# Ordering of the tensor engine's early uses of PSUM bank 0 around the graph-convolution weight transpose in a four-layer GNN kernel

A Trainium2 kernel in raw Bass, reviewed for correctness before it was run.

## The reference

~~~python
import numpy as np
import jax
import jax.numpy as jnp
def _softmax(x, axis=-1):
    return jax.nn.softmax(x, axis=axis)
def _gelu(x):
    return jax.nn.gelu(x, approximate=True)
def _silu(x):
    return jax.nn.silu(x)
def _sigmoid(x):
    return jax.nn.sigmoid(x)
def _layernorm(x, axis=-1, eps=1e-05):
    m = jnp.mean(x, axis=axis, keepdims=True)
    v = jnp.var(x, axis=axis, keepdims=True)
    return (x - m) / jnp.sqrt(v + eps)
def _scatter_add(tgt, idx, src, axis=0):
    return tgt.at[idx].add(src)
def _segment_sum(src, seg, n):
    return jax.ops.segment_sum(src, seg, n)
kernel_name = 'mk_gnn_resnorm_d4_gnn_r8_ded740'
def setup_inputs(seed: int=0):
    np.random.seed(seed)
    _w = jnp.asarray
    def _rec_inputs():
        import jax
        import jax.numpy as jnp
        _gk = jax.random.key(seed)
        x = -0.0003713 + 1 * jax.random.normal(jax.random.fold_in(_gk, 1), (6250, 128), jnp.float32)
        src = jax.random.randint(jax.random.fold_in(_gk, 2), (100000,), 0, 6250, jnp.int32)
        dst = jax.random.randint(jax.random.fold_in(_gk, 3), (100000,), 0, 6250, jnp.int32)
        _o = jnp.argsort(dst, stable=True)
        src = src[_o]
        dst = dst[_o]
        edge_attr_128 = -8.16379e-05 + 0.999858 * jax.random.normal(jax.random.fold_in(_gk, 11), (100000, 128), jnp.float32)
        edge_attr_64 = -5.16925e-05 + 1.00005 * jax.random.normal(jax.random.fold_in(_gk, 12), (100000, 64), jnp.float32)
        return (x, src, dst, edge_attr_128, edge_attr_64)
    x, src, dst, edge_attr_128, edge_attr_64 = _rec_inputs()
    def _L0_gnn_setup():
        import jax, jax.numpy as jnp
        import numpy as np
        NEG_SLOPE = 0.2
        key = jax.random.key(seed)
        ks = jax.random.split(key, 10)
        N, E, D, ED = (12500, 200000, 128, 64)
        x = jax.random.normal(ks[0], (N, D), dtype=jnp.float32)
        edge_index = jax.random.randint(ks[1], (2, E), 0, N, dtype=jnp.int32)
        edge_attr = jax.random.normal(ks[2], (E, ED), dtype=jnp.float32)
        s = 1.0 / np.sqrt(D)
        W = jax.random.normal(ks[3], (D, D), dtype=jnp.float32) * s
        att_src = jax.random.normal(ks[4], (D,), dtype=jnp.float32) * s
        att_dst = jax.random.normal(ks[5], (D,), dtype=jnp.float32) * s
        bias = jnp.zeros((D,), dtype=jnp.float32)
        We = jax.random.normal(ks[6], (ED, D), dtype=jnp.float32) / np.sqrt(ED)
        be = jnp.zeros((D,), dtype=jnp.float32)
        return {'x': x, 'edge_index': edge_index, 'edge_attr': edge_attr, 'W': W, 'att_src': att_src, 'att_dst': att_dst, 'bias': bias, 'We': We, 'be': be}
    _L0_gnn_all = _L0_gnn_setup()
    _L0_gnn_in = {k: v for k, v in _L0_gnn_all.items() if k in ('W', 'att_src', 'att_dst', 'bias', 'We', 'be')}
    del _L0_gnn_all
    def _L1_gnn_setup():
        import jax, jax.numpy as jnp
        import numpy as np
        LOG2 = 0.6931471824645996
        def ssp(x):
            return jax.nn.softplus(x) - LOG2
        N, M, F = (6250, 100000, 128)
        key = jax.random.key(seed)
        ks = jax.random.split(key, 12)
        def glorot(k, shape):
            lim = np.sqrt(6.0 / (shape[0] + shape[1])).astype(np.float32)
            return jax.random.uniform(k, shape, jnp.float32, -lim, lim)
        return {'node': jax.random.normal(ks[0], (N, F), jnp.float32), 'edge': jax.random.normal(ks[1], (M, F), jnp.float32), 'edge_index': jax.random.randint(ks[2], (2, M), 0, N, jnp.int32), 'Wn': glorot(ks[3], (F, 128)), 'We1': glorot(ks[4], (F, 128)), 'be1': jnp.zeros((128,), jnp.float32), 'We2': glorot(ks[5], (128, 128)), 'be2': jnp.zeros((128,), jnp.float32), 'W2': glorot(ks[6], (128, 128)), 'b2': jnp.zeros((128,), jnp.float32), 'W3': glorot(ks[7], (128, 128)), 'b3': jnp.zeros((128,), jnp.float32)}
    _L1_gnn_all = _L1_gnn_setup()
    _L1_gnn_in = {k: v for k, v in _L1_gnn_all.items() if k in ('Wn', 'We1', 'be1', 'We2', 'be2', 'W2', 'b2', 'W3', 'b3')}
    del _L1_gnn_all
    def _L2_gnn_setup():
        import jax, jax.numpy as jnp
        import numpy as np
        N_NODES = 12500
        key = jax.random.key(seed)
        k1, k2, k3 = jax.random.split(key, 3)
        x = jax.random.normal(k1, (N_NODES, 128), dtype=jnp.float32)
        edge_index = jax.random.randint(k2, (2, 200000), 0, N_NODES, dtype=jnp.int64)
        W = jax.random.normal(k3, (128, 128), dtype=jnp.float32) * 0.05
        b = jnp.zeros((128,), dtype=jnp.float32)
        return {'x': x, 'edge_index': edge_index, 'W': W, 'b': b}
    _L2_gnn_all = _L2_gnn_setup()
    _L2_gnn_in = {k: v for k, v in _L2_gnn_all.items() if k in ('W', 'b')}
    del _L2_gnn_all
    def _L3_gnn_setup():
        import jax, jax.numpy as jnp
        import numpy as np
        N_NODES = 1250
        N_EDGES = 80000
        D_IN = 128
        D_HID = 128
        key = jax.random.key(seed)
        k_x, k_e, k_w1, k_w2 = jax.random.split(key, 4)
        x = jax.random.normal(k_x, (N_NODES, D_IN), dtype=jnp.float32)
        edge_index = jax.random.randint(k_e, (2, N_EDGES), 0, N_NODES, dtype=jnp.int32)
        s1 = 1.0 / np.sqrt(D_IN)
        s2 = 1.0 / np.sqrt(D_HID)
        W1 = jax.random.normal(k_w1, (D_IN, D_HID), dtype=jnp.float32) * s1
        b1 = jnp.zeros((D_HID,), dtype=jnp.float32)
        W2 = jax.random.normal(k_w2, (D_HID, D_HID), dtype=jnp.float32) * s2
        b2 = jnp.zeros((D_HID,), dtype=jnp.float32)
        return {'x': x, 'edge_index': edge_index, 'W1': W1, 'b1': b1, 'W2': W2, 'b2': b2}
    _L3_gnn_all = _L3_gnn_setup()
    _L3_gnn_in = {k: v for k, v in _L3_gnn_all.items() if k in ('W1', 'b1', 'W2', 'b2')}
    del _L3_gnn_all
    return {'x': x, 'src': src, 'dst': dst, 'edge_attr_128': edge_attr_128, 'edge_attr_64': edge_attr_64, 'L0_gnn_W': _L0_gnn_in['W'], 'L0_gnn_att_src': _L0_gnn_in['att_src'], 'L0_gnn_att_dst': _L0_gnn_in['att_dst'], 'L0_gnn_bias': _L0_gnn_in['bias'], 'L0_gnn_We': _L0_gnn_in['We'], 'L0_gnn_be': _L0_gnn_in['be'], 'L1_gnn_Wn': _L1_gnn_in['Wn'], 'L1_gnn_We1': _L1_gnn_in['We1'], 'L1_gnn_be1': _L1_gnn_in['be1'], 'L1_gnn_We2': _L1_gnn_in['We2'], 'L1_gnn_be2': _L1_gnn_in['be2'], 'L1_gnn_W2': _L1_gnn_in['W2'], 'L1_gnn_b2': _L1_gnn_in['b2'], 'L1_gnn_W3': _L1_gnn_in['W3'], 'L1_gnn_b3': _L1_gnn_in['b3'], 'L2_gnn_W': _L2_gnn_in['W'], 'L2_gnn_b': _L2_gnn_in['b'], 'L3_gnn_W1': _L3_gnn_in['W1'], 'L3_gnn_b1': _L3_gnn_in['b1'], 'L3_gnn_W2': _L3_gnn_in['W2'], 'L3_gnn_b2': _L3_gnn_in['b2']}
def reference(x, src, dst, edge_attr_128, edge_attr_64, L0_gnn_W, L0_gnn_att_src, L0_gnn_att_dst, L0_gnn_bias, L0_gnn_We, L0_gnn_be, L1_gnn_Wn, L1_gnn_We1, L1_gnn_be1, L1_gnn_We2, L1_gnn_be2, L1_gnn_W2, L1_gnn_b2, L1_gnn_W3, L1_gnn_b3, L2_gnn_W, L2_gnn_b, L3_gnn_W1, L3_gnn_b1, L3_gnn_W2, L3_gnn_b2):
    import jax
    import jax.numpy as jnp
    def _L0_gnn_ref(x, edge_index, edge_attr, W, att_src, att_dst, bias, We, be):
        import jax, jax.numpy as jnp
        import numpy as np
        NEG_SLOPE = 0.2
        N = x.shape[0]
        edge_feat = edge_attr @ We + be
        h = x @ W
        loop = jnp.arange(N, dtype=edge_index.dtype)
        src = jnp.concatenate([edge_index[0], loop])
        dst = jnp.concatenate([edge_index[1], loop])
        a_s = h @ att_src
        a_d = h @ att_dst
        e = jax.nn.leaky_relu(a_s[src] + a_d[dst], NEG_SLOPE)
        seg_max = jax.ops.segment_max(e, dst, num_segments=N)
        e = jnp.exp(e - seg_max[dst])
        denom = jax.ops.segment_sum(e, dst, num_segments=N)
        alpha = e / (denom[dst] + 1e-16)
        out = jax.ops.segment_sum(h[src] * alpha[:, None], dst, num_segments=N)
        return out + bias
    def _L1_gnn_ref(node, edge, edge_index, Wn, We1, be1, We2, be2, W2, b2, W3, b3):
        import jax, jax.numpy as jnp
        import numpy as np
        LOG2 = 0.6931471824645996
        def ssp(x):
            return jax.nn.softplus(x) - LOG2
        N = node.shape[0]
        xn = node @ Wn
        f = ssp(edge @ We1 + be1)
        f = f @ We2 + be2
        msg = xn[edge_index[1]] * f
        agg = jax.ops.segment_sum(msg, edge_index[0], num_segments=N)
        h = ssp(agg @ W2 + b2)
        h = h @ W3 + b3
        return node + h
    def _L2_gnn_ref(x, edge_index, W, b):
        import jax, jax.numpy as jnp
        import numpy as np
        N_NODES = 12500
        N = x.shape[0]
        h = x @ W.T
        loops = jnp.arange(N, dtype=edge_index.dtype)
        src = jnp.concatenate([edge_index[0], loops])
        dst = jnp.concatenate([edge_index[1], loops])
        deg = jax.ops.segment_sum(jnp.ones_like(dst, dtype=h.dtype), dst, num_segments=N)
        dinv = jnp.where(deg > 0, jax.lax.rsqrt(deg), 0.0)
        norm = dinv[src] * dinv[dst]
        msgs = h[src] * norm[:, None]
        out = jax.ops.segment_sum(msgs, dst, num_segments=N)
        return out + b
    def _L3_gnn_ref(x, edge_index, W1, b1, W2, b2):
        import jax, jax.numpy as jnp
        import numpy as np
        N_NODES = 1250
        N_EDGES = 80000
        D_IN = 128
        D_HID = 128
        src = edge_index[0]
        dst = edge_index[1]
        msgs = x[src]
        agg = jax.ops.segment_sum(msgs, dst, num_segments=x.shape[0])
        h = agg + x
        h = jax.nn.relu(h @ W1 + b1)
        out = h @ W2 + b2
        return out
    edge_index = jnp.stack([src, dst])
    x = _layernorm(x + _L0_gnn_ref(x, edge_index, edge_attr_64, L0_gnn_W, L0_gnn_att_src, L0_gnn_att_dst, L0_gnn_bias, L0_gnn_We, L0_gnn_be), axis=-1)
    x = _layernorm(x + _L1_gnn_ref(x, edge_attr_128, edge_index, L1_gnn_Wn, L1_gnn_We1, L1_gnn_be1, L1_gnn_We2, L1_gnn_be2, L1_gnn_W2, L1_gnn_b2, L1_gnn_W3, L1_gnn_b3), axis=-1)
    x = _layernorm(x + _L2_gnn_ref(x, edge_index, L2_gnn_W, L2_gnn_b), axis=-1)
    x = _layernorm(x + _L3_gnn_ref(x, edge_index, L3_gnn_W1, L3_gnn_b1, L3_gnn_W2, L3_gnn_b2), axis=-1)
    return x
_drawn_inputs = setup_inputs
def setup_inputs(seed=0):
    import zlib
    import numpy as np
    out = dict(_drawn_inputs(seed))
    spreads = {'L0_gnn_bias': (0.0, 0.1),
     'L0_gnn_be': (0.0, 0.1),
     'L1_gnn_be1': (0.0, 0.1),
     'L1_gnn_be2': (0.0, 0.1),
     'L1_gnn_b2': (0.0, 0.1),
     'L1_gnn_b3': (0.0, 0.1),
     'L2_gnn_b': (0.0, 0.1),
     'L3_gnn_b1': (0.0, 0.417),
     'L3_gnn_b2': (0.0, 0.321)}
    factors = {}
    for name, (base, spread) in spreads.items():
        noise = np.random.default_rng([zlib.crc32(name.encode()), seed]).standard_normal(out[name].shape)
        drawn = base * np.exp(spread * noise) if base else spread * noise
        out[name] = jnp.asarray(drawn.astype(out[name].dtype))
    for name, factor in factors.items():
        out[name] = (out[name] * factor).astype(out[name].dtype)
    return out
~~~

## The kernel before

This version failed with a data race:

~~~text
PsumBankConflict: PSUM bank conflict (core 0): PE WRITE(bank0) and the earlier Activation READ(bank0) both use PSUM bank 0, partitions 0-31, and nothing orders them: the earlier instruction is Activation instruction #50 and engine PE is only synchronized with Activation instructions through #49. Two engines may not access one 2048-byte PSUM bank within the same 32-partition quadrant at the same time, reads included and whether or not their bytes overlap (here partitions 0-127 on Activation and 0-49 on PE): the bank is one single-ported RAM per partition and the hardware does not arbitrate. On trn2 the NEFF runs to completion and NRT reports TRAINIUM_NC_ERROR_TYPE_PSUM_COLLISION (NRT_EXEC_COMPLETED_WITH_ERR, code 1004), a colliding read can return corrupted data and a colliding Activation or DVE write is mostly dropped; measured for every pairing of a PE write, an Activation read or write and a DVE read or write in one block, clean across quadrants and across banks. Order the two with a semaphore wait, or put them on different banks. (neuron-cc's scheduler fences such pairs, in a pass concourse does not run; Tile serializes the accesses to each PSUM bank.)
Prior Instruction I-48340 : ACT TensorCopy wait:S[gcn_w_turned]>=1 out=[dt.float32@gcn_w_set:[[128, 128], [1, 128]]] in=[dt.float32@bank0_set:[[512, 128], [1, 128]]]  update:S[gcn_w_kept]++1
[cut]
~~~

Parts that the change does not touch are left out, as marked.

~~~python
from contextlib import ExitStack
import concourse.bass as bass
from concourse import mybir
F32, BF16, I32, U32 = mybir.dt.float32, mybir.dt.bfloat16, mybir.dt.int32, mybir.dt.uint32
ALU = mybir.AluOpType
ACT = mybir.ActivationFunctionType
AX = mybir.AxisListType
P = 128
N, E, D = 6250, 100000, 128
NB = -(-N // P)
LAST = N - (NB - 1) * P
FULL = (NB - 1) * P
GRP = 4
STEPS = -(-(E // P + 1 + NB - 1) // GRP) * GRP
TICKS = STEPS // GRP
SG = -(-STEPS // P)
SW = SG * P
EW = STEPS * P
LOGN = 17
PLACES = 1 << LOGN
SF = PLACES // P
LOGF = SF.bit_length() - 1
LP = -(-E // SF)
LREST = E - (LP - 1) * SF
NO_NODE = 7000
SRC_BITS, EID_BITS = 13, 17
KEY_BASE = 0x40000000
KEY_MASK = KEY_BASE - 1
PAD_KEY = 0x7F000000
SIGN = 0x80000000
BIG = float(2 ** 100)
LOG2 = 0.6931471824645996
SLOPE = 0.2
EPS = 1e-5
RT = 10
RING = RT * GRP
SPAN = 16 * GRP
ARENA_WORDS = 29900
BAD_SRC = 8000
FT = 3
CHUNKS = -(-E // P)
FTICKS = -(-CHUNKS // GRP)
EC = FTICKS * GRP * P
HR = 6
SETS = [list(range(b, min(b + GRP, NB))) for b in range(0, NB, GRP)]
NS = len(SETS)
TRIOS = [list(range(b, min(b + 3, NB))) for b in range(0, NB, 3)]
# ... lines 48 to 68 left out
PLAN = sort_plan()
# ... lines 70 to 89 left out
def build_program(nc, A, out):
    with ExitStack() as ctx:
        def sb(name, shape, dt=F32):
            return ctx.enter_context(nc.sbuf_tensor(name, shape, dt))
        def dram(name, shape, dt=F32):
            return nc.dram_tensor(name, shape, dt, kind="Internal").ap()
        def sem(name):
            return ctx.enter_context(nc.semaphore(name))
# ... lines 98 to 111 left out
        bank = [ctx.enter_context(nc.psum_tensor(f"bank{i}", [P, 512], F32)) for i in range(8)]
# ... lines 113 to 132 left out
        MATS = ("L0_gnn_W", "L1_gnn_Wn", "L1_gnn_We1", "L1_gnn_We2", "L1_gnn_W2", "L1_gnn_W3",
                "L2_gnn_W", "L3_gnn_W1", "L3_gnn_W2")
        ROWS = ("L0_gnn_att_src", "L0_gnn_att_dst", "L0_gnn_bias", "L1_gnn_be2", "L1_gnn_b3",
                "L2_gnn_b", "L3_gnn_b2")
        COLS = ("L1_gnn_be1", "L1_gnn_b2", "L3_gnn_b1")
# ... lines 138 to 140 left out
        WEIGHTS_IN = 16 * (len(MATS) + len(ROWS) + len(COLS))
# ... lines 142 to 285 left out
        local_row_in = [sem(f"local_row_in{k}") for k in range(3)]
        fold_done, fold_taken, gcn_w_turned, gcn_w_kept = (
            sem(n) for n in ("fold_done", "fold_taken", "gcn_w_turned", "gcn_w_kept"))
        acc_zeroed = sem("acc_zeroed")
        n1_res, n1_mean, n1_std, n1_x, n1_turned, n1_kept, n1_done, n1_rows = (
# ... lines 291 to 301 left out
        IOTAS, CONSTANTS = 5, 6
        LAYERS = {"gat": 0, "cf": 1, "gcn": 2, "gin": 3}
# ... lines 304 to 873 left out
        def scalar(e):
# ... lines 875 to 943 left out
            e.wait_ge(gcn_w_turned, 1)
            e.copy(gcn_w[:, :], bank[0][:, 0:P]).then_inc(gcn_w_kept, 1)
            e.wait_ge(keys_made, 1)
            flag = e.register("unsorted_s").__enter__()
# ... lines 948 to 968 left out
                if t >= SPAN // GRP:
                    e.wait_ge(paired, t - SPAN // GRP + 1)
                e.copy(parts[:, 0, 0, c + 1:c + 1 + GRP], a_dst[:, i:i + GRP]).then_inc(dst_put, 1)
            def gat_weight(t):
                r = t % 4
                weight, edge2 = small["weight"][:, r, :], small["edge2"][:, r, :]
                e.wait_ge(edge_made, t + 1)
                q = own(e.activation(edge2, edge2, ACT.Relu, scale=-1.0))
                e.wait_ge(own.sem, q)
                if t >= 4:
                    e.wait_ge(hot_weighted, t - 3)
                e.activation(weight, edge2, ACT.Exp, scale=-1.0).then_inc(weight_made, 1)
                e.wait_ge(drop_made, t + 1)
                if t >= 4:
                    e.wait_ge(summed, (t - 3) * GRP)
                e.activation(small["scale"][:, r, :], small["drop"][:, r, :], ACT.Exp).then_inc(scale_made, 1)
                e.wait_ge(weight_made, t + 1)
                if t > 1:
                    e.wait_ge(product_done, t - 1)
                for s in range(GRP):
                    ins = e.activation(hot[t % 2][:, s, :], hot_bf[t % HR][:, s, :], ACT.Copy, scale=weight[:, s:s + 1])
                ins.then_inc(hot_weighted, 1)
            def second_list():
                for _ in range(4):
                    yield
                yield from sort_keys(1)
            def softplus(n, wid, m, bk, col, done, free, log_made):
                e.wait_ge(done, n + 1)
                if n > 1:
                    e.wait_ge(free, n - 1)
                q = own(e.activation(m[n % 2][:, 0:wid], bk[:, 0:wid], ACT.Abs, bias=cols[col][:, 0:1]))
                e.wait_ge(own.sem, q)
                q = own(e.activation(m[n % 2][:, 0:wid], m[n % 2][:, 0:wid], ACT.Exp, scale=-1.0))
                e.wait_ge(own.sem, q)
                e.activation(m[n % 2][:, 0:wid], m[n % 2][:, 0:wid], ACT.Ln, bias=1.0).then_inc(log_made, 1)
            def f_made_of(u):
                e.wait_ge(f_done, u + 1)
                if u > 1:
                    e.wait_ge(f_out[u % 2], 16 * (u // 2))
                e.copy(filters[u % 2][:, :, :], bank[1][:, :].rearrange("p (s d) -> p s d", s=GRP)).then_inc(f_made, 1)
            def f_soft(u):
                softplus(u, GRP * P, magn, bank[0], "L1_gnn_be1", f_hidden, f_plus, f_log)
            e.wait_ge(gat_ready, 1)
            background = [count_below(1, list_index["src"]), second_list()]
            for t in range(TICKS + 9):
                weave([], background, background_turns(t))
                for lag, fn in ((3, f_soft), (1, gat_dst), (6, gat_weight), (5, f_made_of)):
                    if 0 <= t - lag < (FTICKS if fn in (f_soft, f_made_of) else TICKS):
                        fn(t - lag)
            for g in background:
                run(g)
            def root(n, mean, rs):
                b0, b1 = span(n)
                e.wait_ge(mean, n + 1)
                q = own(e.activation(rstd[:, b0:b1], moments[:, b0:b1, 1], ACT.Ln, bias=eps_col[:, 0:1]))
                e.wait_ge(own.sem, q)
                e.activation(rstd[:, b0:b1], rstd[:, b0:b1], ACT.Exp, scale=-0.5).then_inc(rs, 1)
            def keep(n, buf, bk, turned, used, kept):
                e.wait_ge(turned, n + 1)
                if n > 1:
                    e.wait_ge(used, n - 1)
                e.copy(buf[n % 2][:, 0:width(n)], bk[:, 0:width(n)]).then_inc(kept, 1)
            for t in range(NS + 8):
                n = t - 7
                if 0 <= n < NS:
                    b0, b1 = span(n)
                    e.wait_ge(n1_done, n + 1)
                    e.copy(xn[:, b0:b1, :],
                           bank[6 + n % 2][:, 0:width(n)].rearrange("p (b d) -> p b d", d=D)).then_inc(n1_rows, 1)
                n = t - 5
                if 0 <= n < NS:
                    keep(n, xt, bank[4 + n % 2], n1_turned, n1_done, n1_kept)
                n = t - 1
                if 0 <= n < NS:
                    root(n, n1_mean, n1_std)
            for n in range(TICKS):
                e.wait_ge(m_hot, n + 1)
                for s in range(GRP):
                    i = n * GRP + s
                    if i:
                        e.wait_ge(degree_added, i)
                    e.activation(hot_copy[:, :], hot_n[n % 2][:, s * P:(s + 1) * P], ACT.Copy,
                                 accum_out=degree_part[:, i:i + 1]).then_inc(degree_added, 1)
            e.wait_ge(degree_summed, 1)
            q = own(e.activation(inv_sqrt_deg[:, :], bank[2][:, 0:NB], ACT.Ln, bias=1.0))
            e.wait_ge(own.sem, q)
            e.activation(inv_sqrt_deg[:, :], inv_sqrt_deg[:, :], ACT.Exp, scale=-0.5).then_inc(degree_rooted, 1)
            e.wait_ge(plain_summed, STEPS)
            for t in range(NS + 12):
                n = t - 9
                if 0 <= n < NS:
                    keep(n, third_buf, bank[5], n2_xturned, n2_third, n2_xkept)
                n = t - 6
                if 0 <= n < NS:
                    root(n, n2_mean, n2_rstd)
                n = t - 3
                if 0 <= n < NS:
                    softplus(n, width(n), nmagn, bank[2 + n % 2], "L1_gnn_b2", n2_first, n2_plus, n2_log)
                n = t - 1
                if 0 <= n < NS:
                    keep(n, xt, bank[n % 2], n2_turned, n2_first, n2_kept)
            for t in range(NS + 5):
                n = t - 4
                if 0 <= n < NS:
                    b0, b1 = span(n)
                    e.wait_ge(n3_x, n + 1)
                    e.copy(acc[:, b0:b1, 0:D], x_sb[:, b0:b1, :]).then_inc(n3_acc, 1)
                n = t - 1
                if 0 <= n < NS:
                    root(n, n3_mean, n3_std)
            e.wait_ge(plain_summed, 3 * STEPS)
            for t in range(NS + 9):
                n = t - 6
                if 0 <= n < NS:
                    root(n, n4_mean, n4_std)
                n = t - 3
                if 0 <= n < NS:
                    wid = width(n)
                    e.wait_ge(n4_first, n + 1)
                    if n > 1:
                        e.wait_ge(n4_second, n - 1)
                    e.activation(nplus[n % 2][:, 0:wid], bank[2 + n % 2][:, 0:wid], ACT.Relu,
                                 bias=cols["L3_gnn_b1"][:, 0:1]).then_inc(n4_relu, 1)
                n = t - 1
                if 0 <= n < NS:
                    keep(n, xt, bank[n % 2], n4_turned, n4_first, n4_kept)
        def tensor(e):
            def sort_keys(i):
                cur, n = 0, 0
                for at, (kind, k) in enumerate(PLAN):
                    if kind == "flip":
                        yield
                    elif kind == "turn":
                        for h in range(2):
                            if h:
                                e.wait_ge(sort_kept[i], n)
                            else:
                                e.wait_ge(sort_step[i], steps_before(at))
                            for q in range(4 * h, 4 * h + 4):
                                ins = e.transpose(bank[3][:, (q % 4) * P:(q % 4 + 1) * P],
                                                  keys[cur][:, q * P:(q + 1) * P].bitcast(F32), ident[:, :])
                            ins.then_inc(sort_turned[i], 1)
                            n += 1
                    cur = 1 - cur
                    yield
            def step_table(i):
                e.wait_ge(counted, NB * (i + 1))
                e.wait_ge(list_sorted, i + 1)
                e.matmul(bank[3][:, 0:NB + 1], ones[0:LP, :], below[i][:, :], start=True, stop=True
                         ).then_inc(offsets_summed, 1)
                for _ in range(10):
                    yield
                n = 0
                for piece in range(2):
                    for _ in range(2):
                        yield
                    e.wait_ge(win_made, 2 * i + piece + 1)
                    for h in range(2):
                        lo, hi = h * 512, min((h + 1) * 512, SW)
                        if n:
                            e.wait_ge(win_taken, 4 * i + n)
                        for g in range(lo // P, hi // P):
                            ins = e.transpose(bank[3][:, (g % 4) * P:(g % 4 + 1) * P], win_f[:, g * P:(g + 1) * P],
                                              ident[:, :])
                        ins.then_inc(win_turned, 1)
                        n += 1
                        yield
            e.wait_ge(constants, CONSTANTS)
            e.wait_ge(descents_made, 1)
            e.matmul(bank[3][0:1, 0:1], descents[:, :], ones[0:LP, 0:1], start=True, stop=True
                     ).then_inc(descents_summed, 1)
            e.wait_ge(x_loaded, 32)
            for n in range(len(TRIOS) + 1):
                if n < len(TRIOS):
                    if n:
                        e.wait_ge(table_kept, n)
                    for k, b in enumerate(TRIOS[n]):
                        ins = e.transpose(bank[5][:, k * P:(k + 1) * P], x_sb[:, b, :], ident[:, :])
                    ins.then_inc(table_turned, 1)
                if n:
                    n1 = n - 1
                    e.wait_ge(table_kept, n)
                    if n1 == 0:
                        e.wait_ge(gat_w_made, 1)
                    if n1 > 1:
                        e.wait_ge(table_put, n1 - 1)
                    for k in range(len(TRIOS[n1])):
                        ins = e.matmul(bank[6 + n1 % 2][:, k * (D + 2):(k + 1) * (D + 2)],
                                       xt[n1 % 2][:, k * P:(k + 1) * P], gat_w[:, :], start=True, stop=True)
                    ins.then_inc(table_done, 1)
            e.wait_ge(fold_made, 2)
            for k, (mat, col) in enumerate((("L1_gnn_We2", "L1_gnn_be1"), ("L1_gnn_W3", "L1_gnn_b2"))):
                e.matmul(bank[4][:, k * P:(k + 1) * P], fold_col[col][:, 0:1].to_broadcast([P, P]), mats[mat][:, :],
                         start=True, stop=True).then_inc(fold_done, 1)
            e.transpose(bank[0][:, 0:P], mats["L2_gnn_W"][:, :], ident[:, :]).then_inc(gcn_w_turned, 1)
            e.wait_ge(keys_made, 1)
            flag = e.register("unsorted_t").__enter__()
            e.load(flag, unsorted[:, :])
            with e.If_ne(flag, 0):
                run(sort_keys(0))
                with e.Fori(0, CHUNKS) as _:
                    e.wait_ge(row_ready, 1)
                    e.sem_clear(row_ready)
                    e.transpose(bank[0][:, 0:P], order_row, ident[:, :]).then_inc(row_turned, 1)
                    e.wait_ge(col_made, 1)
                    e.sem_clear(col_made)
                    e.matmul(bank[0][:, P:2 * P], mats["L1_gnn_We1"][:, :], order_col, start=True, stop=True
                             ).then_inc(f_hidden, 1)
                    e.wait_ge(f_plus, 1)
                    e.sem_clear(f_plus)
                    e.matmul(bank[0][:, 2 * P:3 * P], plus[0][:, 0:P], mats["L1_gnn_We2"][:, :], start=True, stop=True
                             ).then_inc(f_done, 1)
            run(step_table(0))
            e.wait_ge(selfs_made, 1)
            e.transpose(bank[0][0:NB + 1, 0:P], dst_part[:, :], ident[:, :])
            e.transpose(bank[0][0:NB + 1, P:2 * P], self_logit[:, :], ident[:, :]).then_inc(selfs_turned, 1)
            half = SW // 2
            e.wait_ge(selfs_kept, 1)
            e.wait_ge(win_taken, 4)
            for a in range(2):
                for q in range(2):
                    e.matmul(bank[1 + 2 * a + q][:, 0:half], part_t[:, a, :], block_hot[:, q * half:(q + 1) * half],
                             start=True, stop=True).then_inc(selfs_spread, 1)
            e.wait_ge(gat_ready, 1)
            e.wait_ge(table_put, len(TRIOS))
            def gat_mask(t):
                e.wait_ge(hot_made, t + 1)
                bk = bank[2]
                if t:
                    e.wait_ge(max_taken, t)
                e.matmul(bk[:, :], neg_big_row[:, :], ones_row[0:1, :], start=True, stop=False)
                for s in range(GRP):
                    o = bk[:, s * P:(s + 1) * P]
                    e.matmul(o, hot_bf[t % HR][:, s, :], big_ident[:, :], start=False, stop=False)
                    if s == 0:
                        e.wait_ge(ring[t % RT], ring_value("gat", t))
                    ins = e.matmul(o, gathered[:, slot(t, s), D + 1:D + 2].to_broadcast([P, P]), ident[:, :],
                                   start=False, stop=(s == GRP - 1))
                ins.then_inc(masked, 1)
            def gat_pair(t):
                e.wait_ge(hot_turned, t + 1)
                e.wait_ge(parts_split, t + 1)
                if t > 1:
                    e.wait_ge(pair_taken, t - 1)
                if t > 4:
                    e.wait_ge(summed, (t - 4) * GRP)
                for s in range(GRP):
                    c = (t * GRP + s) % SPAN + 1
                    o = pair_place(t)[:, 6 * s:6 * s + 6].rearrange("p (k a) -> p k a", a=2)
                    ins = e.matmul(o, hot_t[t % 3][:, s * P:(s + 1) * P], upper[:, :, :, c], start=True, stop=True)
                ins.then_inc(paired, 1)
            def gat_product(t):
                e.wait_ge(hot_weighted, t + 1)
                e.wait_ge(pair_taken, min(t + 2, TICKS))
                if t > 1:
                    e.wait_ge(summed, (t - 1) * GRP)
                for s in range(GRP):
                    ins = e.matmul(sum_place(t, s), hot[t % 2][:, s, :], gathered[:, slot(t, s), 0:D + 1],
                                   start=True, stop=True)
                ins.then_inc(product_done, 1)
            def f_filter(u):
                e.wait_ge(f_plus, u + 1)
                if u:
                    e.wait_ge(f_made, u)
                e.matmul(bank[1][:, :], ones_row[0:3, 0:P], filter_parts[:, :].unsqueeze(1).to_broadcast([3, GRP, D]),
                         start=True, stop=False)
                for s in range(GRP):
                    ins = e.matmul(bank[1][:, s * P:(s + 1) * P], plus[u % 2][:, s * P:(s + 1) * P],
                                   mats["L1_gnn_We2"][:, :], start=False, stop=(s == GRP - 1))
                ins.then_inc(f_done, 1)
            def f_hidden_of(u):
                e.wait_ge(edge_in[u % 3], 16 * (u // 3 + 1))
                if u:
                    e.wait_ge(f_plus, u)
                e.matmul(bank[0][:, :], mats["L1_gnn_We1"][:, :], edge_t[u % 3][:, :], start=True, stop=True
                         ).then_inc(f_hidden, 1)
            def second_list():
                for _ in range(4):
                    yield
                yield from sort_keys(1)
                yield
                yield from step_table(1)
            e.wait_ge(fold_taken, 2)
            e.wait_ge(gcn_w_kept, 1)
            background = [iter(()), second_list()]
            for t in range(TICKS + 9):
                weave([], background, background_turns(t))
                for lag, fn in ((7, gat_product), (4, gat_pair), (2, gat_mask), (4, f_filter), (2, f_hidden_of)):
                    if 0 <= t - lag < (FTICKS if fn in (f_filter, f_hidden_of) else TICKS):
                        fn(t - lag)
            for g in background:
                run(g)
            e.wait_ge(summed, STEPS)
            e.wait_ge(win_taken, 8)
            def turn(n, bk, src, kept, lag, turned):
                if n >= lag:
                    e.wait_ge(kept, n - lag + 1)
                for k, b in enumerate(SETS[n]):
                    ins = e.transpose(bk[:, k * P:(k + 1) * P], src[:, b, 0:D], ident[:, :])
                ins.then_inc(turned, 1)
            def times(n, bk, buf, mat, done, bias_row=None):
                cnt = len(SETS[n])
                if bias_row is not None:
                    e.matmul(bk[:, 0:cnt * P], ones[0:1, :], bias_row[0:1, :].unsqueeze(1).to_broadcast([1, cnt, D]),
                             start=True, stop=False)
                for k in range(cnt):
                    ins = e.matmul(bk[:, k * P:(k + 1) * P], buf[n % 2][:, k * P:(k + 1) * P], mat[:, :],
                                   start=bias_row is None, stop=(bias_row is None or k == cnt - 1))
                ins.then_inc(done, 1)
            for t in range(NS + 7):
                n = t - 6
                if 0 <= n < NS:
                    e.wait_ge(n1_kept, n + 1)
                    if n > 1:
                        e.wait_ge(n1_rows, n - 1)
                    times(n, bank[6 + n % 2], xt, mats["L1_gnn_Wn"], n1_done)
                n = t - 4
                if 0 <= n < NS:
                    e.wait_ge(n1_x, n + 1)
                    turn(n, bank[4 + n % 2], x_sb, n1_kept, 2, n1_turned)
            e.wait_ge(n1_rows, NS)
            blocks = [e.register(f"block_reg_t{k}").__enter__() for k in range(16)]
            for n in range(TICKS):
                if n % 4 == 0:
                    e.load(blocks, blk_int[0][:, n * GRP:n * GRP + 16])
                e.wait_ge(m_hot, n + 1)
                if n > 1:
                    e.wait_ge(m_made, n - 1)
                for s in range(GRP):
                    b = e.snap(blocks[(n * GRP + s) % 16], min_val=0, max_val=NB)
                    ins = e.matmul(bank[n % 2][:, s * P:(s + 1) * P], hot_n[n % 2][:, s * P:(s + 1) * P],
                                   xn[:, bass.ds(b, 1), :].rearrange("p o d -> p (o d)"), start=True, stop=True)
                ins.then_inc(m_spread, 1)
            def plain_layer(layer, base):
                for n in range(TICKS):
                    e.wait_ge(plain_hot, base + n + 1)
                    e.wait_ge(ring[n % RT], ring_value(layer, n))
                    if base + n > 1:
                        e.wait_ge(plain_summed, (base + n - 1) * GRP)
                    for s in range(GRP):
                        ins = e.matmul(bank[6 + n % 2][:, s * P:(s + 1) * P], hot[n % 2][:, s, :],
                                       gathered[:, slot(n, s), 0:D], start=True, stop=True)
                    ins.then_inc(plain_product, 1)
            e.wait_ge(degree_added, STEPS)
            e.wait_ge(degree_zeroed, 1)
            e.wait_ge(m_made, TICKS)
            for g in range(SG):
                ins = e.transpose(bank[g // 4][:, (g % 4) * P:(g % 4 + 1) * P], degree_part[:, g * P:(g + 1) * P],
                                  ident[:, :])
            ins.then_inc(degree_turned, 1)
            e.wait_ge(degree_kept, 1)
            for g in range(SG):
                ins = e.matmul(bank[2][:, 0:NB], deg_t[:, g, :], group_hot[:, g, :], start=(g == 0), stop=(g == SG - 1))
            ins.then_inc(degree_summed, 1)
            plain_layer("cf", 0)
            e.wait_ge(plain_summed, STEPS)
            for t in range(NS + 12):
                n = t - 10
                if 0 <= n < NS:
                    e.wait_ge(n2_xkept, n + 1)
                    if n > 1:
                        e.wait_ge(n2_rows, n - 1)
                    times(n, bank[6 + n % 2], third_buf, gcn_w, n2_third)
                n = t - 8
                if 0 <= n < NS:
                    e.wait_ge(n2_x, n + 1)
                    turn(n, bank[5], x_sb, n2_xkept, 1, n2_xturned)
                n = t - 4
                if 0 <= n < NS:
                    e.wait_ge(n2_plus, n + 1)
                    if n:
                        e.wait_ge(n2_res, n)
                    times(n, bank[4], nplus, mats["L1_gnn_W3"], n2_second, out_row)
                n = t - 2
                if 0 <= n < NS:
                    e.wait_ge(n2_kept, n + 1)
                    if n > 1:
                        e.wait_ge(n2_plus, n - 1)
                    e.matmul(bank[2 + n % 2][:, 0:width(n)], mats["L1_gnn_W2"][:, :], xt[n % 2][:, 0:width(n)],
                             start=True, stop=True).then_inc(n2_first, 1)
                n = t
                if 0 <= n < NS:
                    turn(n, bank[n % 2], acc, n2_kept, 2, n2_turned)
            e.wait_ge(n2_rows, NS)
            plain_layer("gcn", TICKS)
            plain_layer("gin", 2 * TICKS)
            e.wait_ge(plain_summed, 3 * STEPS)
            for t in range(NS + 5):
                n = t - 4
                if 0 <= n < NS:
                    e.wait_ge(n4_relu, n + 1)
                    if n:
                        e.wait_ge(n4_res, n)
                    times(n, bank[4], nplus, mats["L3_gnn_W2"], n4_second, rows["L3_gnn_b2"])
                n = t - 2
                if 0 <= n < NS:
                    e.wait_ge(n4_kept, n + 1)
                    if n > 1:
                        e.wait_ge(n4_relu, n - 1)
                    e.matmul(bank[2 + n % 2][:, 0:width(n)], mats["L3_gnn_W1"][:, :], xt[n % 2][:, 0:width(n)],
                             start=True, stop=True).then_inc(n4_first, 1)
                n = t
                if 0 <= n < NS:
                    turn(n, bank[n % 2], acc, n4_kept, 2, n4_turned)
        def gpsimd(e):
            def gather(dst, table, index, done):
                e.indirect_dma_start(out=dst, out_offset=None, in_=table,
                                     in_offset=bass.IndirectOffsetOnAxis(ap=index, axis=0)).then_inc(done, 16)
            def windows(i):
                e.wait_ge(starts_made, (1, 3)[i])
                e.wait_ge(list_out, 16 * (i + 1))
                for g in range(SG):
                    gather(window[:, g * P:(g + 1) * P], sorted_keys[i].rearrange("(n o) -> n o", o=1),
                           start_u[:, g:g + 1], windows_in)
            loose = dict(allow_small_or_imprecise_dtypes=True)
            e.iota(iota_free[:, :], [[1, P]], base=0, channel_multiplier=0, **loose).then_inc(iotas, 1)
            e.iota(iota_part[:, :], [[0, 1]], base=0, channel_multiplier=1, **loose).then_inc(iotas, 1)
            e.iota(off_bias[:, :], [[-P, NB + 1]], base=0, channel_multiplier=0, **loose).then_inc(iotas, 1)
            e.iota(step_no[:, :], [[P, SG]], base=0, channel_multiplier=1, **loose).then_inc(iotas, 1)
            e.iota(place[:, :], [[1, SF]], base=0, channel_multiplier=SF).then_inc(iotas, 1)
            windows(0)
            def second_list():
                for _ in range(4):
                    yield
                for kind, _ in PLAN:
                    if kind == "flip":
                        yield
                    yield
                yield
                for _ in range(9):
                    yield
                windows(1)
            e.wait_ge(gat_table_out, 16)
            e.wait_ge(win_taken, 4)
            background = [iter(()), second_list()]
            for t in range(TICKS):
                weave([], background, background_turns(t))
                if t >= RT:
                    e.wait_ge(product_done, t - RT + 1)
                for s in range(GRP):
                    i = t * GRP + s
                    gather(gathered[:, slot(t, s), :], gat_table, pick[0][:, i:i + 1], ring[t % RT])
            for g in background:
                run(g)
            for n in range(NS):
                b0, b1 = span(n)
                e.wait_ge(n1_res, n + 1)
                e.memset(acc[:, b0:b1, 0:D], 0.0).then_inc(acc_zeroed, 1)
            e.memset(xn[:, NB, :], 0.0).then_inc(acc_zeroed, 1)
            def plain_layer(table, which, base):
                for t in range(TICKS):
                    if t >= RT:
                        e.wait_ge(plain_product, base + t - RT + 1)
                    for s in range(GRP):
                        i = t * GRP + s
                        gather(gathered[:, slot(t, s), 0:D], table, pick[which][:, i:i + 1], ring[t % RT])
            for k in range(FT):
                e.wait_ge(m_out[k], 16 * len(range(k, TICKS, FT)))
            plain_layer(message_table, 1, 0)
            e.wait_ge(plain_summed, STEPS)
            e.wait_ge(table_out[0], 16 * NS)
            plain_layer(node_table[0], 0, TICKS)
            e.wait_ge(plain_summed, 2 * STEPS)
            e.wait_ge(table_out[1], 16 * NS)
            plain_layer(node_table[1], 0, 2 * TICKS)
        def sync(e):
            for k, name in enumerate(("dst", "src")):
                tile, flat = list_index[name][:, :].bitcast(I32), A[name]
                e.wait_ge(cleared, k + 1)
                e.dma_start(tile[0:LP - 1, :], flat[0:(LP - 1) * SF].rearrange("(p f) -> p f", f=SF)
                            ).then_inc(index_loaded, 16)
                e.dma_start(tile[LP - 1:LP, 0:LREST], flat[(LP - 1) * SF:E].rearrange("(p f) -> p f", p=1)
                            ).then_inc(index_loaded, 16)
            e.wait_ge(cleared, 4)
            e.dma_start(ahead[0:LP - 1, :].bitcast(I32), A["dst"][1:(LP - 1) * SF + 1].rearrange("(p f) -> p f", f=SF)
                        ).then_inc(ahead_loaded, 16)
            e.dma_start(ahead[LP - 1:LP, 0:LREST - 1].bitcast(I32),
                        A["dst"][(LP - 1) * SF + 1:E].rearrange("(p f) -> p f", p=1)).then_inc(ahead_loaded, 16)
            e.dma_start(x_sb[:, 0:NB - 1, :], A["x"][0:FULL, :].rearrange("(b p) d -> p b d", p=P)
                        ).then_inc(x_loaded, 16)
            e.dma_start(x_sb[0:LAST, NB - 1, :], A["x"][FULL:N, :]).then_inc(x_loaded, 16)
            for name in MATS:
                e.dma_start(mats[name][:, :], A[name]).then_inc(weights_loaded, 16)
            for name in ROWS:
# ... lines 1453 to 1564 left out
INPUTS = ["x", "src", "dst", "edge_attr_128", "L0_gnn_W", "L0_gnn_att_src", "L0_gnn_att_dst", "L0_gnn_bias",
          "L1_gnn_Wn", "L1_gnn_We1", "L1_gnn_be1", "L1_gnn_We2", "L1_gnn_be2", "L1_gnn_W2", "L1_gnn_b2",
          "L1_gnn_W3", "L1_gnn_b3", "L2_gnn_W", "L2_gnn_b", "L3_gnn_W1", "L3_gnn_b1", "L3_gnn_W2", "L3_gnn_b2"]
def kernel(**inputs):
# ... lines 1569 to 1575 left out
    for name in INPUTS + ["edge_cols"]:
        arrays[name] = edge_cols if name == "edge_cols" else np.ascontiguousarray(inputs[name])
        args[name] = nc.dram_tensor(name, arrays[name].shape, mybir.dt.from_np(arrays[name].dtype),
                                    kind="ExternalInput").ap()
    out = nc.dram_tensor("out", (N, D), F32, kind="ExternalOutput").ap()
# ... lines 1581 to 1583 left out
~~~

## The change

The kernel runs four GNN layers in hand-synchronised Bass, with each engine's program written out separately. Early on, the tensor engine transposes `L2_gnn_W` through PSUM bank 0 and the scalar engine copies the result to `gcn_w`. The change makes the tensor engine wait for that copy (`gcn_w_kept`) before its next writes to bank 0: the loop of the unsorted-input branch and the self-loop transposes. The later wait in front of the main edge loop is then redundant and is removed.

~~~diff
--- before.py
+++ after.py
@@ -1165,8 +1165,9 @@
             flag = e.register("unsorted_t").__enter__()
             e.load(flag, unsorted[:, :])
             with e.If_ne(flag, 0):
                 run(sort_keys(0))
+                e.wait_ge(gcn_w_kept, 1)
                 with e.Fori(0, CHUNKS) as _:
                     e.wait_ge(row_ready, 1)
                     e.sem_clear(row_ready)
                     e.transpose(bank[0][:, 0:P], order_row, ident[:, :]).then_inc(row_turned, 1)
@@ -1179,8 +1180,9 @@
                     e.matmul(bank[0][:, 2 * P:3 * P], plus[0][:, 0:P], mats["L1_gnn_We2"][:, :], start=True, stop=True
                              ).then_inc(f_done, 1)
             run(step_table(0))
             e.wait_ge(selfs_made, 1)
+            e.wait_ge(gcn_w_kept, 1)
             e.transpose(bank[0][0:NB + 1, 0:P], dst_part[:, :], ident[:, :])
             e.transpose(bank[0][0:NB + 1, P:2 * P], self_logit[:, :], ident[:, :]).then_inc(selfs_turned, 1)
             half = SW // 2
             e.wait_ge(selfs_kept, 1)
@@ -1248,9 +1250,8 @@
                 yield from sort_keys(1)
                 yield
                 yield from step_table(1)
             e.wait_ge(fold_taken, 2)
-            e.wait_ge(gcn_w_kept, 1)
             background = [iter(()), second_list()]
             for t in range(TICKS + 9):
                 weave([], background, background_turns(t))
                 for lag, fn in ((7, gat_product), (4, gat_pair), (2, gat_mask), (4, f_filter), (2, f_hidden_of)):
~~~

## The check

The check is the build for the chip, then a run in the instruction-level simulator with its race detector on. The run must end, and the outputs must be finite and agree with the reference within bounds. The ways it can end:

A. it passes
B. a data race: two accesses to the same memory (SBUF, PSUM or DRAM) that nothing orders, a PSUM bank conflict among them
C. a semaphore race: a wait that different increments can meet, or an increment or clear that is not ordered with a wait and can change what the wait sees
D. deadlock or hang: instructions wait on each other for ever, whether the build finds the cycle, the simulator stops, or the run times out
E. NaN or inf turns up in an output or on the way
F. wrong values: finite, but they differ from the reference by more than the check allows
G. a read of memory that was never written or still holds another tile's data, or an access out of bounds
H. the build refuses the kernel: no space, an operand or instruction that the hardware rules do not allow, or a check of the builder such as low-precision accumulation
I. the chip stops the program with an error

## The review, before the run

**The reported conflict.** PE writes bank 0 with `e.transpose(bank[0][:, 0:P], mats["L2_gnn_W"]...)`. Activation reads it with `e.copy(gcn_w[:, :], bank[0][:, 0:P]).then_inc(gcn_w_kept, 1)`. The next PE writer on the sorted path is `bank[0][0:NB + 1, 0:P]`. With NB = 49 that is partitions 0-49, exactly the write in the message. The PSUM page of the Trainium skill says any two engines in one bank and quadrant collide, whichever bytes they touch. The new `e.wait_ge(gcn_w_kept, 1)` stands directly before this write, so the pair is ordered.

**The unsorted branch.** Its loop also writes bank 0 (columns 0 to 3P), and its wait precedes the `Fori`. `sort_keys(0)` before it touches only bank 3. `dst` comes in sorted, so the branch should be skipped, and the wait after the branch is unconditional.

**Counts and deadlock.** `gcn_w_kept` is incremented once and never cleared in the code shown, so two waits for 1 are sound. Activation makes the copy before its own `keys_made` wait and flag load. Its own wait is only for `gcn_w_turned`, which PE has already issued. No cycle arises.

**The removed wait.** PE runs in order and both its paths pass the new unconditional wait before `f_hidden_of`. `gcn_w` itself is read much later by PE, also behind that wait.

**Other bank handovers after this point:**
- Bank 0, self-loop transposes to `f_hidden_of`: `selfs_kept` is waited. Reuse per tick waits `f_plus`, which follows Activation's `f_log`.
- Bank 1, last filter to the message loop: there is no direct wait on the last `f_made`. FTICKS = 196 and TICKS = 208, so PE later waits for `hot_weighted` of ticks that Activation runs after `f_made_of(195)`. Safe.
- Bank 2: `gat_mask` waits `max_taken`. The degree matmul and its Activation reader precede the `n2_kept` that PE waits on.
- Bank 3: `win_taken` 4 before the spread, 8 after the edge loop. SW = 896, so half = 448 columns fit one bank.
- Banks 5, 6, 7 from the table build: the last `table_kept`, and `table_put` for all trios, are waited.
- Banks 6/7 across layers: `n1_rows` NS, `plain_summed` STEPS, `n2_rows` NS. Closed.
- Banks 0/1 for degree: `m_made` TICKS. Banks 2/3 in norm 2: `n2_plus` n-1. Bank 4: `n2_res`. Bank 5: `n2_xkept` with lag 1.

**Ring.** A gather of tick t waits `product_done` or `plain_product` of tick t-10. Increments of the next lap cannot meet a wait of the earlier one.

**Least trusted place.** The fold matmuls write bank 4, while `e.wait_ge(fold_taken, 2)` still stands after the self-loop spread. That spread writes `bank[1 + 2 * a + q]`, which is bank 4 for a = q = 1. This has the same shape as the bug just mended.

It is safe if the fold reader's engine takes both results before it raises something PE waits on earlier, namely `win_taken`, `selfs_made` or `selfs_kept`. That is the natural order, since `fold_made` must precede the step table or PE would stall, but the vector program is not shown. In the old run PE was synchronised with Activation through #49, right up to the copy #50. No fold read can therefore sit unordered on Activation just before the copy.

**Not visible.** `sum_place` and `pair_place` are left out. Four sums of 129 columns need 516 columns, so each tick spans two banks, and the pairs must avoid the banks being summed or be ordered against their reads by waits. The waits (`summed` at (t-4)·GRP, `pair_taken` at t+2) look designed for that, but it cannot be proven here.

**Numerics, shapes, reads.** The edit adds no data path, operand or allocation. The rest of the arithmetic stands as before, and the old run never reached its end to confirm it.

A 0.62, B 0.21, C 0.03, D 0.03, E 0.01, F 0.06, G 0.02, H 0.01, I 0.01

Forecast: A.

## The result

The version failed with a data race.

~~~text
RaceCondition: Single-core race (core 0)
READ(arena) without proper synchronization with prior op WRITE(arena) which is Pool instruction #870, but this READ is only synchronized with Pool instructions through #10.
Prior Instruction I-83094 :  PL Memset out=[dt.float32@arena_set+11543:[[29900, 128], [1, 128]]] mode=Const constant=0  update:S[acc_zeroed]++1
Current Instruction I-75139 :  PE Matmult out=[dt.float32@bank1_set+384:[[512, 128], [1, 128]]] in=[dt.float32@arena_set:R[PE_tmp_75137][[29900, 128], [1, 128]], dt.float32@arena_set+14871:[[29900, 128], [1, 128]]] start_tensor_calc=True stop_tensor_calc=True tile_size=(128, 128) tile_position=(0, 0)  update:S[message_spread]++1
~~~

## The repair

A later version passed the same check. Against the failing version:

~~~diff
--- before.py
+++ after.py
@@ -1282,18 +1282,19 @@
                     e.wait_ge(n1_kept, n + 1)
                     if n > 1:
                         e.wait_ge(n1_rows, n - 1)
                     times(n, bank[6 + n % 2], xt, mats["L1_gnn_Wn"], n1_done)
                 n = t - 4
                 if 0 <= n < NS:
                     e.wait_ge(n1_x, n + 1)
                     turn(n, bank[4 + n % 2], x_sb, n1_kept, 2, n1_turned)
             e.wait_ge(n1_rows, NS)
+            e.wait_ge(acc_zeroed, NS + 1)
             blocks = [e.register(f"block_reg_t{k}").__enter__() for k in range(16)]
             for n in range(TICKS):
                 if n % 4 == 0:
                     e.load(blocks, blk_int[0][:, n * GRP:n * GRP + 16])
                 e.wait_ge(m_hot, n + 1)
                 if n > 1:
                     e.wait_ge(m_made, n - 1)
                 for s in range(GRP):
                     b = e.snap(blocks[(n * GRP + s) % 16], min_val=0, max_val=NB)
~~~

## Why

**The lines.** On Pool, after the gathers of the GAT layer, the program clears an extra block of `xn`: `e.memset(xn[:, NB, :], 0.0).then_inc(acc_zeroed, 1)`. On PE, the message loop picks a block by register, `b = e.snap(blocks[(n * GRP + s) % 16], min_val=0, max_val=NB)`, and reads `xn[:, bass.ds(b, 1), :]`. The range includes NB, so this loop can read the block that Pool clears.

PE guards the loop with `e.wait_ge(n1_rows, NS)`. That semaphore counts Activation's copies into `xn[:, b0:b1, :]`, which cover blocks 0 to NB-1 only. Block NB comes from Pool under a different semaphore, `acc_zeroed`, and the printed PE program has no wait on it.

**The message, matched.** The reading matmul writes `bank1_set+384`. The loop uses `bank[n % 2]` and columns from `s*P`, so `n` is odd and `s` is 3. Its register-addressed input is the `xn` block. The fixed input, words 14871 to 14998 of the arena, does not meet the memset's words 11543 to 11670, so the overlap lies in the register-addressed read.

The prior write is a Pool `Memset` of 128 words that raises `acc_zeroed`. NB is 49, so there are NS = 13 sets: twelve of four blocks and one of a single block. Two memsets could therefore have this one-block shape: the last `acc` one, and the one on `xn[:, NB, :]`. The `xn` memset fits the reader. If `acc` shared words with `xn`, clearing it would clash with the rows Activation writes into `xn` in the same phase. This is an inference, because the arena's allocation is left out.

**Why no other wait helps.** Pool's `xn` memset has no wait of its own; in Pool's order it stands behind the `n1_res` waits of the set loop. PE's `m_hot`, `m_made` and `n1_rows` waits might have carried the order indirectly through the vector program, which is left out. The detector shows that they do not: PE is "only synchronized with Pool instructions through #10", while the memset is #870.

**The change under review.** Its lines have nothing to do with this race. They concern bank 0 and `gcn_w_kept`. The earlier run stopped at that bank conflict; this one went past it to the message loop, which is far later in PE's program. The wait was already missing in the version before, whose run stopped earlier.

**The repair.** One line, `e.wait_ge(acc_zeroed, NS + 1)`, stands before the loop's first read of `xn`. Pool raises `acc_zeroed` 13 times in the set loop and once on the `xn` memset, 14 in all and NS + 1. Only that count guarantees the `xn` memset, since NS is already met by the `acc` memsets. PE runs in order, so one wait covers all 208 ticks.

It adds no cycle in the lines shown. In Pool's code before the memsets, the `product_done` waits concern matmuls PE has already issued. The `n1_res` waits belong, by their name, to the normalisation that feeds `n1_rows`, which PE has just waited for. The passing run confirms that the wait is met. The line adds the missing ordering edge itself, so it cures the fault and does not merely silence the detector.

**Not settled.** The real value of `b` at the reported matmul, what block NB held before the memset, and whether the contents of `hot_n` would have hidden stale words are not shown.

## On a chip

The race is real on a chip: the overview page of the Trainium skill says engines run in parallel and that unsynchronised access to the same memory is a hazard, and nothing makes PE wait for Pool's memset. Whether it changes an output depends on timing, on what block NB held before and on the left-out `hot_n` contents, so actual damage is not shown.

## The review in hindsight

The review rightly judged the reported bank 0 conflict closed, and the run, which went past it, bears that out. It then treated the rest of the kernel mainly as PSUM bank handovers. Its line "Banks 6/7 across layers: `n1_rows` NS, `plain_summed` STEPS, `n2_rows` NS. Closed." is right about the banks, and the repaired version passed with those waits. What is missing is a second check: `n1_rows` was looked at as the release of banks 6 and 7, but not as the guard of the `xn` contents that PE reads next.

It also wrote "The edit adds no data path, operand or allocation", which is true, and noted that the old run never reached its end. It did not go on to check who writes and who reads `xn`, although code after the first failure had not been shown clean by the earlier run.

The printed lines held the sign. In them `xn` has two writers: Activation for `b0:b1`, and Pool for index `NB`. The reader's `max_val=NB` allows the second. Searching the tensor program for `acc_zeroed` finds no wait. An indirect order through the left-out vector program was possible, so this was a strong suspicion and not a proof, but it deserved the least-trusted place.

The place it named instead, the fold matmuls in bank 4, passed unchanged in the repaired version. B did get 0.21, but for no place in `xn`.

## What to carry to other kernels

When a hand-synchronised kernel stops at its first race, treat everything after that point as unchecked and review it afresh, whatever the edit touches. For each SBUF tensor, list every writer, including a memset of an extra padding block on another engine, and match each one to a wait in the reader. Where a register picks the block, take its whole declared range. Check that the wait's count covers the very increment that belongs to that write: here NS would not do, and NS + 1 does.
